# Rebalanced load queues, reordered start-up row maxima, output projection folded into an attention unit, and wider banking for the first expert's gate products

A Trainium2 kernel in raw Bass, reviewed for correctness before it was run.

## The reference

~~~python
import numpy as np
import jax
import jax.numpy as jnp
def _softmax(x, axis=-1):
    return jax.nn.softmax(x, axis=axis)
def _gelu(x):
    return jax.nn.gelu(x, approximate=True)
def _silu(x):
    return jax.nn.silu(x)
def _sigmoid(x):
    return jax.nn.sigmoid(x)
def _layernorm(x, axis=-1, eps=1e-05):
    m = jnp.mean(x, axis=axis, keepdims=True)
    v = jnp.var(x, axis=axis, keepdims=True)
    return (x - m) / jnp.sqrt(v + eps)
def _scatter_add(tgt, idx, src, axis=0):
    return tgt.at[idx].add(src)
def _segment_sum(src, seg, n):
    return jax.ops.segment_sum(src, seg, n)
kernel_name = 'mk_flamingo_gated_d1_seqx_r8_7691e2'
def setup_inputs(seed: int=0):
    np.random.seed(seed)
    _w = jnp.asarray
    def _rec_inputs():
        import jax
        import jax.numpy as jnp
        _rk = jax.random.key(seed)
        x = -0.0002928 + 1 * jax.random.normal(jax.random.fold_in(_rk, 1), (8, 56, 128), jnp.float32)
        _lenS = 56 - jax.random.randint(jax.random.fold_in(_rk, 7), (8,), 0, max(1, 56 // 4) + 1, jnp.int32)
        _lenS2 = 1500 - jax.random.randint(jax.random.fold_in(_rk, 8), (8,), 0, max(1, 1500 // 4) + 1, jnp.int32)
        _ctx_1024P = jax.random.normal(jax.random.fold_in(_rk, 11), (8, 16, 128), jnp.float32)
        _ctx_1024c = jax.random.dirichlet(jax.random.fold_in(_rk, 511), 0.3 * jnp.ones((16,), jnp.float32), (8, 1500))
        _ctx_1024t = jnp.einsum('bsk,bkd->bsd', _ctx_1024c, _ctx_1024P)
        _ctx_1024t = _ctx_1024t * jax.lax.rsqrt(jnp.mean(jnp.square(_ctx_1024t)) + 1e-12) * 0.953939
        ctx_1024 = 2.81802e-05 + 1.00001 * (_ctx_1024t + 0.3 * jax.random.normal(jax.random.fold_in(_rk, 611), (8, 1500, 128), jnp.float32))
        _g = jax.random.normal(jax.random.fold_in(_rk, 9001), (2, 1), jnp.float32)
        _g = jnp.sign(_g) * jnp.maximum(jnp.abs(_g), 1.0) + (_g == 0) * 1.0
        g_xattn = _g[0]
        g_ffn = _g[1]
        return (x, ctx_1024, g_xattn, g_ffn)
    x, ctx_1024, g_xattn, g_ffn = _rec_inputs()
    def _L0_xattn_setup():
        import jax, jax.numpy as jnp
        import numpy as np
        D_MODEL = 128
        N_HEADS = 16
        HEAD_DIM = D_MODEL // N_HEADS
        key = jax.random.key(seed)
        k1, k2, k3, k4, k5, k6 = jax.random.split(key, 6)
        B, T_q, T_kv = (4, 128, 512)
        s = 1.0 / np.sqrt(D_MODEL)
        return {'query': jax.random.normal(k1, (B, T_q, D_MODEL), dtype=jnp.float32), 'kv_source': jax.random.normal(k2, (B, T_kv, D_MODEL), dtype=jnp.float32), 'w_q': jax.random.normal(k3, (D_MODEL, D_MODEL), dtype=jnp.float32) * s, 'w_k': jax.random.normal(k4, (D_MODEL, D_MODEL), dtype=jnp.float32) * s, 'w_v': jax.random.normal(k5, (D_MODEL, D_MODEL), dtype=jnp.float32) * s, 'w_o': jax.random.normal(k6, (D_MODEL, D_MODEL), dtype=jnp.float32) * s}
    _L0_xattn_all = _L0_xattn_setup()
    _L0_xattn_in = {k: v for k, v in _L0_xattn_all.items() if k in ('w_q', 'w_k', 'w_v', 'w_o')}
    del _L0_xattn_all
    def _L0_ffn_setup():
        import jax, jax.numpy as jnp
        import numpy as np
        H = 128
        F = 512
        E = 8
        TOP_K = 2
        B, S = (1, 256)
        key = jax.random.key(seed)
        k0, k1, k2, k3 = jax.random.split(key, 4)
        hidden_states = jax.random.normal(k0, (B, S, H), dtype=jnp.float32)
        gate_w = jax.random.normal(k1, (E, H), dtype=jnp.float32) * 0.02
        gate_up_w = jax.random.normal(k2, (E, 2 * F, H), dtype=jnp.float32) * 0.02
        down_w = jax.random.normal(k3, (E, H, F), dtype=jnp.float32) * 0.02
        return {'hidden_states': hidden_states, 'gate_w': gate_w, 'gate_up_w': gate_up_w, 'down_w': down_w}
    _L0_ffn_all = _L0_ffn_setup()
    _L0_ffn_in = {k: v for k, v in _L0_ffn_all.items() if k in ('gate_w', 'gate_up_w', 'down_w')}
    del _L0_ffn_all
    return {'x': x, 'ctx_1024': ctx_1024, 'g_xattn': g_xattn, 'g_ffn': g_ffn, 'L0_xattn_w_q': _L0_xattn_in['w_q'], 'L0_xattn_w_k': _L0_xattn_in['w_k'], 'L0_xattn_w_v': _L0_xattn_in['w_v'], 'L0_xattn_w_o': _L0_xattn_in['w_o'], 'L0_ffn_gate_w': _L0_ffn_in['gate_w'], 'L0_ffn_gate_up_w': _L0_ffn_in['gate_up_w'], 'L0_ffn_down_w': _L0_ffn_in['down_w']}
def reference(x, ctx_1024, g_xattn, g_ffn, L0_xattn_w_q, L0_xattn_w_k, L0_xattn_w_v, L0_xattn_w_o, L0_ffn_gate_w, L0_ffn_gate_up_w, L0_ffn_down_w):
    import jax
    import jax.numpy as jnp
    def _L0_xattn_ref(query, kv_source, w_q, w_k, w_v, w_o):
        import jax, jax.numpy as jnp
        import numpy as np
        D_MODEL = 128
        N_HEADS = 16
        HEAD_DIM = D_MODEL // N_HEADS
        B, T_q, _ = query.shape
        T_kv = kv_source.shape[1]
        q = (query @ w_q.T).reshape(B, T_q, N_HEADS, HEAD_DIM)
        k = (kv_source @ w_k.T).reshape(B, T_kv, N_HEADS, HEAD_DIM)
        v = (kv_source @ w_v.T).reshape(B, T_kv, N_HEADS, HEAD_DIM)
        scale = HEAD_DIM ** (-0.5)
        attn = jax.nn.softmax(jnp.einsum('bqhd,bkhd->bhqk', q, k) * scale, axis=-1)
        out = jnp.einsum('bhqk,bkhd->bqhd', attn, v).reshape(B, T_q, D_MODEL)
        return out @ w_o.T
    def _L0_ffn_ref(hidden_states, gate_w, gate_up_w, down_w):
        import jax, jax.numpy as jnp
        import numpy as np
        H = 128
        F = 512
        E = 8
        TOP_K = 2
        B, S = (1, 256)
        b, s, h = hidden_states.shape
        x = hidden_states.reshape(-1, h)
        router_logits = x @ gate_w.T
        probs = jax.nn.softmax(router_logits.astype(jnp.float32), axis=-1)
        topw, sel = jax.lax.top_k(probs, TOP_K)
        topw = topw / jnp.sum(topw, axis=-1, keepdims=True)
        topw = topw.astype(x.dtype)
        combine = jnp.sum(jax.nn.one_hot(sel, E, dtype=x.dtype) * topw[..., None], axis=1)
        gu = jnp.einsum('th,efh->etf', x, gate_up_w)
        gate, up = (gu[..., :F], gu[..., F:])
        hact = up * jax.nn.gelu(gate, approximate=False)
        expert_out = jnp.einsum('etf,ehf->eth', hact, down_w)
        out = jnp.einsum('eth,te->th', expert_out, combine)
        return out.reshape(b, s, h)
    x = x + jnp.tanh(g_xattn[0]) * _L0_xattn_ref(_layernorm(x, axis=-1), ctx_1024, L0_xattn_w_q, L0_xattn_w_k, L0_xattn_w_v, L0_xattn_w_o)
    x = x + jnp.tanh(g_ffn[0]) * _L0_ffn_ref(_layernorm(x, axis=-1), L0_ffn_gate_w, L0_ffn_gate_up_w, L0_ffn_down_w)
    return x
_drawn_inputs = setup_inputs
def setup_inputs(seed=0):
    import zlib
    import numpy as np
    out = dict(_drawn_inputs(seed))
    spreads = {}
    factors = {'L0_ffn_gate_w': 8.0, 'L0_ffn_gate_up_w': 7.562, 'L0_ffn_down_w': 7.538}
    for name, (base, spread) in spreads.items():
        noise = np.random.default_rng([zlib.crc32(name.encode()), seed]).standard_normal(out[name].shape)
        drawn = base * np.exp(spread * noise) if base else spread * noise
        out[name] = jnp.asarray(drawn.astype(out[name].dtype))
    for name, factor in factors.items():
        out[name] = (out[name] * factor).astype(out[name].dtype)
    return out
~~~

## The kernel before

This version passed the check below.

Parts that the change does not touch are left out, as marked.

~~~python
from contextlib import ExitStack
import concourse.bass as bass
from concourse import mybir
B, TQ, D = 8, 56, 128
TK = 1500
H, HD = 16, 8
E, F = 8, 512
EPS = 1e-5
SCALE = HD ** -0.5
TOK = B * TQ
NR = 4
RT = TOK // NR
KT = -(-TK // 128)
LAST = TK - 128 * (KT - 1)
KPAD = 128 * KT
NCH = 3
CK = 512
PARTS = [(0, CK), (CK, TK - CK)]
G, GC = 4, 4 * TQ
NP, PC = 8, 2 * TQ
SC = H * TQ
VP = 17
VW = VP * (NP - 1) + 32
HP = NP // 2
MR = 96
KR = MR + 2 * HP
MOVES = 16 * 3
NU = 2 * B
RUN = 4
RUNS = KT // RUN
FIRST_EXP = 3
FIRST_NORM = 3
UM = NCH * HP
AHEAD = UM // 2
RING = UM + 3
RING0 = UM + AHEAD + 3
TAIL = 7
NB = 3
FT = F // 128
OWN = (NR - 1) * RT
COMB_MADE = 11
def chunk(n):
    return CK * n, min(CK, TK - CK * n)
def max_product(n, first):
    if first and n < HP:
        return n, 0
# ... lines 47 to 49 left out
def flamingo_block(nc, x, ctxT, g_attn, g_ffn, wqT, wkT, wvT, wo, gwT, guT, dnT, out):
    f32, f32r = mybir.dt.float32, mybir.dt.float32r
    ALU, ACT, AX = mybir.AluOpType, mybir.ActivationFunctionType, mybir.AxisListType
    with ExitStack() as stack:
        def sb(name, shape, dt=f32):
            return stack.enter_context(nc.sbuf_tensor(name, shape, dt))
        def pb(name, shape):
            return stack.enter_context(nc.psum_tensor(name, shape, f32))
        def sem(name):
            return stack.enter_context(nc.semaphore(name))
# ... lines 60 to 113 left out
        GATE, UP, DOWN = range(3)
# ... lines 115 to 128 left out
        score_ps = pb("score_ps", [128, 3, 512])
        max_ps = pb("max_ps", [128, 3, 512])
        o_ps = pb("o_ps", [128, 512])
        misc_ps = pb("misc_ps", [128, 512])
        q_banks = [max_ps[:, 0, :], max_ps[:, 1, :], o_ps[:, :], misc_ps[:, :]]
        token_banks = [misc_ps[:, D * r:D * r + D] for r in range(NR)]
        xT_ps = max_ps[:, 1, :]
        gate_banks = [score_ps[:, 0, :], score_ps[:, 1, :]]
        up_banks = [score_ps[:, 2, :], misc_ps[:, :], max_ps[:, 2, :]]
        out_banks = gate_banks + up_banks[0:2]
        x_loaded, wo_loaded, ffn_loaded, g_loaded = map(sem, ("x_loaded", "wo_loaded", "ffn_loaded", "g_loaded"))
        wk_loaded, wq_loaded, wv_loaded = map(sem, ("wk_loaded", "wq_loaded", "wv_loaded"))
        ctx_begun = [sem("ctx_begun0"), sem("ctx_begun1")]
        ctx_loaded = [sem("ctx_loaded0"), sem("ctx_loaded1")]
        kx_begun = [sem("kx_begun0"), sem("kx_begun1")]
        kx_loaded = [[sem(f"kx_loaded{u}{g}") for g in range(2)] for u in range(4)]
        consts, mask_ready, select_all, cleared, pool_step = map(sem, ("consts", "mask_ready", "select_all", "cleared", "pool_step"))
        scratch_ready = sem("scratch_ready")
        var_ready, rstd_ready, xn_ready, xT_done, xT_saved = map(sem, ("var_ready", "rstd_ready", "xn_ready", "xT_done", "xT_saved"))
# ... lines 148 to 195 left out
            for row, src in ((0, k_high), (1, k_low), (2, k_high)):
                eng.dma_start(kx[32 * row:32 * row + 32, 2 * par + h, g, start:start + size].bitcast(f32),
                              src[r:r + 32, par, start:start + size].bitcast(f32)).then_inc(landed, 16)
        @block.sync
        def _(sp):
            def move_unit(par, h):
                for g in range(2):
                    move_keys(sp, par, h, g, (0, TK), kx_loaded[2 * par + h][g])
            sp.dma_start(x_sb[:, :, :], x).then_inc(x_loaded, 16)
            sp.dma_start(wk_sb[:, :], wkT).then_inc(wk_loaded, 16)
            sp.dma_start(ctx_sb[:, 0, 0:CK], ctxT[0][:, 0:CK]).then_inc(ctx_begun[0], 16)
            sp.dma_start(ctx_sb[:, 0, CK:2 * CK], ctxT[0][:, CK:2 * CK]).then_inc(ctx_begun[1], 16)
            sp.dma_start(ctx_sb[:, 0, 2 * CK:TK], ctxT[0][:, 2 * CK:TK]).then_inc(ctx_loaded[0], 16)
            sp.dma_start(ctx_sb[:, 1, 0:TK], ctxT[1]).then_inc(ctx_loaded[1], 16)
            sp.wait_ge(k_low_saved, 1)
            for g in range(2):
                move_keys(sp, 0, 0, g, PARTS[0], kx_begun[g])
            sp.wait_ge(k_low_saved, NCH)
            for g in range(2):
                move_keys(sp, 0, 0, g, PARTS[1], kx_loaded[0][g])
            move_unit(0, 1)
            sp.wait_ge(v_done, NCH)
            sp.dma_start(ctx_sb[:, 0, 0:TK], ctxT[2]).then_inc(ctx_loaded[0], 16)
            sp.wait_ge(k_low_saved, 2 * NCH)
            move_unit(1, 0)
            move_unit(1, 1)
            sp.dma_start(wo_sb[:, :, :], wo).then_inc(wo_loaded, 16)
            def body(i, par, ctx_next=True):
                b = batch(i, par)
                if ctx_next:
                    sp.wait_ge(v_done, NCH * (b + 2))
                    sp.dma_start(ctx_sb[:, 1 - par, 0:TK], ctxT[b + 3]).then_inc(ctx_loaded[1 - par], 16)
                sp.wait_ge(k_low_saved, NCH * (b + 3))
                sp.wait_ge(scores_done, KT * (2 * b + 1))
                move_unit(par, 0)
                sp.wait_ge(scores_done, KT * (2 * b + 2))
                move_unit(par, 1)
                load_expert(b)
            def load_expert(e):
                sp.dma_start(gu_sb[:, e, :], guT[:, e, :]).then_inc(ffn_loaded, 16)
                sp.dma_start(dn_sb[:, e, :, :], dnT[:, e, :, :]).then_inc(ffn_loaded, 16)
            with sp.Fori(0, 2) as i:
                body(i, 0)
# ... lines 239 to 241 left out
            for e in range(B - 2, E):
                load_expert(e)
            sp.wait_ge(out_ready, NR)
            sp.dma_start(out, out_sb[:, :, :]).then_inc(stored, 16)
            sp.wait_ge(stored, 16)
        @block.gpsimd
        def _(pool):
# ... lines 249 to 315 left out
            ones_rows(3)
            def normalise(i, par, h, turn=RING + RUN):
                u = unit(i, par, h)
                half = "p (s c) -> p s c"
                pool.wait_ge(max_taken, ring(u, turn) + 1)
                nc.gpsimd.tensor_tensor(o_norm[:, i, 2 * h:2 * h + 2, par, :],
                                        o_sb[:, PC * h:PC * h + PC].rearrange(half, s=2),
                                        inv_den[:, PC * h:PC * h + PC].rearrange(half, s=2), ALU.mult
                                        ).then_inc(o_norm_ready, 1)
            def body(i, par):
                b = batch(i, par)
# ... lines 327 to 335 left out
            with pool.Fori(0, B // 2 - 1) as i:
                body(i, 0)
                body(i, 1)
            pool.wait_ge(scores_done, KT * (NU - 4) + 1)
            stage(B - 1, 1, 1)
            normalise(3, 0, 0)
            def weights_rest(kind, e, par, made):
                pool.wait_ge(weights_high, made)
                nc.gpsimd.tensor_tensor(weight_parts[:, kind, par, 1, :], weights_of(kind, e),
                                        weight_parts[:, kind, par, 0, :].bitcast(f32), ALU.subtract
                                        ).then_inc(weights_low, 1)
            def split_weights(kind, e, made):
                nc.gpsimd.tensor_copy(weight_parts[:, kind, e, 0, :], weights_of(kind, e)).then_inc(weights_high, 1)
                weights_rest(kind, e, e, made)
            def select(e, par):
                nc.gpsimd.tensor_copy(expert_now[:, par, :], expert_sel[:, e, :].bitcast(f32)).then_inc(select_ready, 1)
            pool.wait_ge(ffn_loaded, 16 * (1 + 2 * E))
            pool.wait_ge(scores_done, KT * (NU - 2))
            split_weights(GATE, 0, 1)
            normalise(3, 0, 1)
            pool.wait_ge(nm_step, 3 * NU)
            split_weights(GATE, 1, 2)
            pool.wait_ge(var_ready, 2)
# ... lines 359 to 381 left out
                weights_rest(UP, e + 1, 1 - par, e + 16)
            with pool.Fori(0, 2) as i:
                expert(i, 0)
                expert(i, 1)
            expert(2, 0)
            last_expert(2, 1)
            last_expert(3, 0)
        @block.scalar
        def _(act):
            act.dma_start(wq_sb[:, :, :], wqT).then_inc(wq_loaded, 16)
            act.dma_start(wv_sb[:, :], wvT).then_inc(wv_loaded, 16)
            act.dma_start(gates[:, 0:1], g_attn.partition_broadcast(128)).then_inc(g_loaded, 16)
            act.dma_start(gates[:, 1:2], g_ffn.partition_broadcast(128)).then_inc(g_loaded, 16)
            act.dma_start(gw_sb[:, :], gwT).then_inc(ffn_loaded, 16)
            act.wait_ge(scratch_ready, 1)
            nc.scalar.activation(scratch[:, :], scratch[:, :], ACT.Exp).then_inc(exp_done, FIRST_EXP)
            def k_copy(b, par, n, bank, whole=True):
                start, size = chunk(n)
                act.wait_ge(k_done, NCH * b + n + 1)
                nc.scalar.activation(k_high[:, par, start:start + size], bank[:, 0:size], ACT.Copy
                                     ).then_inc(k_saved, 1 if whole else 2)
                if whole:
                    nc.scalar.activation(k_full[:, start:start + size], bank[:, 0:size], ACT.Copy).then_inc(k_saved, 1)
            def keys_moved(i, par):
                for h in range(2):
                    for g in range(2):
                        act.wait_ge(kx_loaded[2 * par + h][g], MOVES * (i + 1))
            def v_copy(b, par, n):
                act.wait_ge(v_done, 3 * b + n + 1)
                dst = v_sb[:, par, 4 * n:4 * n + 4, 0:VP * NP].rearrange("k t (p c) -> k t p c", p=NP)[:, :, :, 0:16]
                src = misc_ps[:, :].rearrange("k (t p c) -> k t p c", t=4, p=NP)
                nc.scalar.activation(dst, src, ACT.Copy).then_inc(v_saved, 1)
            def exp_tile(i, par, h, t):
                act.wait_ge(scores_done, KT * unit(i, par, h) + t + 1)
                nc.scalar.activation(probs[:, (KT * h + t) % 8, :], score_ps[:, t % 3, 0:SC // 2],
                                     ACT.Exp, scale=SCALE).then_inc(exp_done, 1)
            def o_copy(i, par, h):
                u = unit(i, par, h)
                act.wait_ge(o_norm_ready, u + FIRST_NORM - 1)
                act.wait_ge(pv_done, RUNS * (u + 1))
                nc.scalar.activation(o_sb[:, PC * h:PC * h + PC], o_ps[:, PC * h:PC * h + PC], ACT.Copy
                                     ).then_inc(o_saved, 1)
            def q_copy(g):
                act.wait_ge(q_done, g + 1)
                nc.scalar.activation(q_parts[:, g, :], q_banks[g][0:MR, 0:TOK], ACT.Copy).then_inc(q_high_saved, 1)
            k_copy(0, 0, 0, score_ps[:, 0, :], whole=False)
            act.wait_ge(xT_done, 1)
            nc.scalar.activation(xnT[:, :], misc_ps[:, 0:TOK], ACT.Copy).then_inc(xT_saved, 1)
            k_copy(0, 0, 1, score_ps[:, 1, :], whole=False)
# ... lines 431 to 435 left out
            for g in (2, 3):
                nc.scalar.activation(q_full[g - 2], q_banks[g][64:MR, 0:TOK], ACT.Copy).then_inc(q_full_saved, 1)
            act.wait_ge(cleared, 2)
            for n in range(NCH):
                v_copy(0, 0, n)
            act.wait_ge(g_loaded, 32)
            nc.scalar.activation(tanh_g[:, :], gates[:, :], ACT.Tanh).then_inc(tanh_ready, 1)
            act.wait_ge(q_rest_saved, 2)
            for n in range(NCH):
                k_copy(1, 1, n, score_ps[:, n, :])
            v_copy(1, 1, 0)
            def evacuate(i, par, h, c):
# ... lines 448 to 450 left out
                elif h == 1 and c == 2:
                    act.wait_ge(pv_done, RUNS * (2 * b + 1) + 1)
                    v_copy(b + 2, par, 0)
                else:
                    if h == 0:
                        keys_moved(i, par)
                    k_copy(b + 2, par, (c + 1) % NCH, misc_ps)
            def attention(i, par, h, jobs=(0, 1, 2)):
                for c in range(RUNS):
                    for t in range(RUN * c, RUN * c + RUN):
# ... lines 461 to 474 left out
                exp_tile(3, 1, 1, t)
                if t == 2:
                    o_copy(3, 1, 0)
            o_copy(3, 1, 1)
            act.wait_ge(xT_done, 2)
            nc.scalar.activation(xnT[:, 0:OWN], xT_ps[:, 0:OWN], ACT.Copy).then_inc(xT_saved, 1)
            nc.scalar.activation(x_high[:, 0:OWN], xT_ps[:, 0:OWN], ACT.Copy).then_inc(xT_saved, 1)
            def weights_copy(kind, e, par):
                nc.scalar.activation(weight_parts[:, kind, par, 0, :], weights_of(kind, e), ACT.Copy).then_inc(weights_high, 1)
            def gelu(e, par, j):
                act.wait_ge(gate_done, FT * e + j + 1)
                nc.scalar.activation(gelu_sb[:, par, j, :], gate_banks[j % 2][:, 0:TOK], ACT.Gelu).then_inc(gelu_ready, 1)
            act.wait_ge(ffn_loaded, 16 * (1 + 2 * E))
            act.wait_ge(xT_done, 3)
            nc.scalar.activation(xnT[:, OWN:TOK], xT_ps[:, OWN:TOK], ACT.Copy).then_inc(xT_saved, 1)
            nc.scalar.activation(x_high[:, OWN:TOK], xT_ps[:, OWN:TOK], ACT.Copy).then_inc(xT_saved, 1)
            act.wait_ge(router_step, 2)
            nc.scalar.activation(pr[:, :, :], logits[:, :, :], ACT.Exp).then_inc(logits_exp, 1)
            nc.scalar.activation(scratch[:, :], tanh_g[:, 0:1], ACT.Gelu)
            act.wait_ge(pv_done, RUNS * NU)
            for n in range(2 * FT):
                if n == FT:
                    weights_copy(GATE, 2, 0)
                gelu(n // FT, n // FT, n % FT)
            act.wait_ge(combT_done, 1)
            nc.scalar.activation(combT, max_ps[0:16, 1, 0:TOK], ACT.Copy).then_inc(combT_saved, 1)
            def expert(i, par, split_gate=True):
                e = batch(i, par)
                def next_gelu(j):
                    gelu(e + 2, par, j)
                for j in range(FT):
                    act.wait_ge(hact_full, FT * e + j + 1)
                    nc.scalar.activation(hact_parts[:, j, 0, :], hact[:, j, :], ACT.Copy).then_inc(hact_high, 1)
                    if j == 1:
# ... lines 509 to 522 left out
            weights_copy(UP, E - 1, 1)
            act.wait_ge(down_done, E * FT)
            nc.scalar.activation(yT, o_ps[:, 0:TOK], ACT.Copy).then_inc(y_saved, 1)
        @block.vector
        def _(dve):
            ln = [0]
            def layer_norm(src, turn, first, end, between=None):
                for r in range(first, end):
                    nc.vector.bn_stats(stats[:, r, :], src[:, r, :]).then_inc(ln_step, 1)
# ... lines 532 to 538 left out
                                        ).then_inc(var_ready, 1)
                if between:
                    between()
                dve.wait_ge(rstd_ready, turn)
                for r in range(first, end):
                    nc.vector.tensor_scalar(xn[:, r, :], src[:, r, :], mean_var[:, r, 0:1], rstd[:, r:r + 1],
                                            ALU.subtract, ALU.mult).then_inc(xn_ready, 1)
            def attended(turn, first, end):
                for r in range(first, end):
                    dve.wait_ge(wo_done, turn - 1)
                    nc.vector.scalar_tensor_tensor(x1[:, r, :], token_banks[r][0:RT, :], tanh_g[0:RT, 0:1],
                                                   x_sb[:, r, :], ALU.mult, ALU.add).then_inc(x1_ready, 1)
                dve.wait_ge(x1_ready, end)
                layer_norm(x1, turn, first, end)
            def k_rest(b, n, bank):
                start, size = chunk(n)
                dve.wait_ge(k_saved, 2 * (NCH * b + n + 1))
                nc.vector.tensor_tensor(k_low[:, 0, start:start + size], bank[:, 0:size],
                                        k_high[:, 0, start:start + size].bitcast(f32), ALU.subtract
                                        ).then_inc(k_low_saved, 1)
            def take_max(turn, bank, n, first=False, turns=1):
                p, c = max_product(n, first)
                size = chunk(c)[1]
                dve.wait_ge(max_done, turn + 1)
                nc.vector.reduce_max(part_max[:, p, c:c + 1], max_ps[0:PC, bank, 0:size],
                                     AX.X).then_inc(max_taken, turns)
            def negate_max(v, taken):
# ... lines 566 to 572 left out
                dve.wait_ge(nm_step, 3 * v + 3)
            def max_rows(turn, bank, par, h, turns=1):
                dve.wait_ge(max_done, turn + 1)
                dst = qx[MR:KR, par, 2 * h:2 * h + 2, :].rearrange("r g (p c) -> r (g p) c", p=2)
                full = [2 * HP, HP, PC]
                nc.vector.tensor_tensor(dst, bc(max_ps[0:2 * HP, bank, 0:PC].unsqueeze(1), full),
                                        bc(pair_mask[:, :].unsqueeze(2), full), ALU.mult).then_inc(max_taken, turns)
            def invert(u, h, turn, bank):
                dve.wait_ge(o_norm_ready, u + FIRST_NORM - 1)
                dve.wait_ge(max_done, turn + 1)
                nc.vector.reciprocal(inv_den[:, PC * h:PC * h + PC], max_ps[:, bank, 0:PC]).then_inc(max_taken, 1)
            nc.vector.memset(blank, 0.0).then_inc(blank_ready, 1)
            nc.vector.memset(scratch[:, :], 0.0).then_inc(scratch_ready, 1)
            nc.vector.memset(ctx_sb[:, 0, TK:KPAD], 0.0).then_inc(o_norm_ready, 1)
            nc.vector.memset(ctx_sb[:, 1, TK:KPAD], 0.0).then_inc(o_norm_ready, FIRST_NORM - 1)
            nc.vector.memset(o_sb[:, PC:2 * PC], 1.0).then_inc(o_saved, 1)
            values = v_sb[:, :, :, 0:VP * NP].rearrange("k a t (p c) -> k (a t) p c", p=NP)
# ... lines 590 to 607 left out
            q_rest(1)
            k_rest(0, 2, score_ps[:, 2, :])
            dve.wait_ge(mask_ready, 1)
            dve.wait_ge(q_low_saved, 2)
            block_diagonal(nc.vector, 0, 0, 0).then_inc(qx_ready, 1)
            for n in range(UM):
                take_max(n, n % 3, n, first=True)
            negate_max(0, UM)
            take_max(UM, 0, 0)
            take_max(UM + 1, 1, 1)
            max_rows(UM + 2, 2, 0, 0)
            for n in range(2, AHEAD):
                take_max(UM + 1 + n, (1 + n) % 3, n, turns=3 if n == AHEAD - 1 else 1)
            def attention(i, par, h, after=True):
                u = unit(i, par, h)
                for n in range(RUN):
                    take_max(ring(u, n), n % 3, AHEAD + n)
                invert(u - 1, 1 - h, ring(u, RUN), RUN % 3)
                for n in (5, 6):
                    take_max(ring(u, n), n % 3, AHEAD + n - 1)
# ... lines 628 to 647 left out
            invert(NU - 1, 1, ring(NU - 2, TAIL + 2), (TAIL + 2) % 3)
            dve.wait_ge(max_taken, ring(NU - 2, TAIL + 2) + 1)
            nc.vector.tensor_tensor(o_norm[:, NR - 1, 2:4, 1, :], o_sb[:, PC:2 * PC].rearrange("p (s c) -> p s c", s=2),
                                    inv_den[:, PC:2 * PC].rearrange("p (s c) -> p s c", s=2), ALU.mult
                                    ).then_inc(o_norm_ready, 1)
            def x_rest(first, end, saved):
                dve.wait_ge(xT_saved, saved)
                nc.vector.tensor_tensor(x_low[:, first:end], xnT[:, first:end], x_high[:, first:end].bitcast(f32),
# ... lines 656 to 699 left out
            def expert(i, par):
                e = batch(i, par)
                def product(j):
                    gated, multiplied = counts(dve, FT * e + j + 1, FT * e + j + 1)
                    dve.wait_ge(gelu_ready, gated)
                    dve.wait_ge(up_done, multiplied)
                    nc.vector.tensor_tensor(hact[:, j, :], up_banks[j % NB][:, 0:TOK], gelu_sb[:, par, j, :],
# ... lines 707 to 745 left out
        def _(pe):
# ... lines 747 to 750 left out
            def v_project(par, n):
                for k in range(4):
                    t = 4 * n + k
                    last = nc.tensor.matmul(misc_ps[:, 128 * k:128 * k + 128], ctx_sb[:, par, 128 * t:128 * t + 128],
                                            wv_sb[:, :], start=True, stop=True)
                last.then_inc(v_done, 1)
            def scores(i, par, h, t, rows=0):
                if t == 0:
                    pe.wait_ge(max_taken, rows)
                    pe.wait_ge(kx_ones, 2 * par + h + 1)
                pe.wait_ge(exp_done, KT * unit(i, par, h) + t + FIRST_EXP - 2)
                m = 128 if t < KT - 1 else LAST
                for g in range(2):
                    last = nc.tensor.matmul(score_ps[0:m, t % 3, GC * g:GC * g + GC],
                                            kx[0:KR, 2 * par + h, g, 128 * t:128 * t + m],
                                            qx[0:KR, par, 2 * h + g, :], start=True, stop=True)
                last.then_inc(scores_done, 1)
            def next_bank(turn):
                pe.wait_ge(max_taken, turn - 2)
            def max_scores(i, par, h, n, turn, bank, first=False, turns=1):
                v, slot = unit(i, par, h), 2 * par + h
                p, c = max_product(n, first)
# ... lines 773 to 782 left out
            def attend(i, par, h, q):
# ... lines 784 to 787 left out
                for t in range(RUN * q, RUN * q + RUN):
                    m = 128 if t < KT - 1 else LAST
                    for j in range(HP):
                        p = HP * h + j
                        last = nc.tensor.matmul(o_ps[32 * j:32 * j + 32, PC * h:PC * h + PC],
                                                v_sb[0:m, par, t, VP * p:VP * p + 32],
                                                probs[0:m, (KT * h + t) % 8, PC * j:PC * j + PC],
                                                start=(t == 0), stop=(t == KT - 1), skip_group_check=True)
                last.then_inc(pv_done, 1)
            def transpose_max(v, turn, bank, turns=1):
                pe.wait_ge(nm_step, 3 * (v + 1))
                next_bank(turn)
                nc.tensor.matmul(max_ps[0:2 * HP, bank, 0:PC],
                                 neg_max_parts[:, :, :].bitcast(f32).rearrange("t a p -> t (a p)"),
                                 ident[0:PC, 0:PC], start=True, stop=True).then_inc(max_done, turns)
            def denominators(u, h, turn, bank):
                pe.wait_ge(o_saved, u + 2)
                next_bank(turn)
                nc.tensor.matmul(max_ps[:, bank, 0:PC], den_sel[:, :], o_sb[:, PC * h:PC * h + PC], start=True, stop=True
                                 ).then_inc(max_done, 1)
            def project(i, par, h, c):
                b = batch(i, par)
                if h == 0 and c < 2:
# ... lines 811 to 823 left out
            for _ in range(3):
                nc.tensor.matmul(misc_ps[:, :], blank[:, 0:128], blank, start=True, stop=True)
            pe.wait_ge(wk_loaded, 16)
            pe.wait_ge(ctx_begun[0], 16)
            k_project(0, 0, 0, score_ps[:, 0, :])
            pe.wait_ge(ident_ready, 1)
            for r in range(NR):
                pe.wait_ge(xn_ready, r + 1)
                last = nc.tensor.matmul(misc_ps[:, RT * r:RT * r + RT], xn[:, r, :], ident[0:RT, 0:RT],
                                        start=True, stop=True)
            last.then_inc(xT_done, 1)
            pe.wait_ge(ctx_begun[1], 16)
            k_project(0, 0, 1, score_ps[:, 1, :])
# ... lines 837 to 849 left out
            for n in range(UM):
                if n < HP and n % 2 == 0:
                    pe.wait_ge(kx_begun[n // 2], MOVES)
                if n >= HP and n % 4 == 0:
                    pe.wait_ge(kx_loaded[0][n // 8], MOVES)
                max_scores(0, 0, 0, n, n, n % 3, first=True)
                if n in (2, 4, 6):
                    if n == 2:
                        pe.wait_ge(q_full_saved, 2)
                    else:
                        pe.wait_ge(v_saved, n // 2 - 1)
                    v_project(0, n // 2 - 1)
                if n in (7, 9, 11):
                    if n == 7:
                        pe.wait_ge(ctx_loaded[1], 16)
                        pe.wait_ge(k_low_saved, NCH)
                    k_project(1, 1, n // 2 - 3, score_ps[:, n // 2 - 3, :])
            max_scores(0, 0, 1, 0, UM, 0)
            max_scores(0, 0, 1, 1, UM + 1, 1)
            pe.wait_ge(v_saved, NCH)
            v_project(1, 0)
            transpose_max(0, UM + 2, 2)
            for n in range(2, AHEAD):
                max_scores(0, 0, 1, n, UM + 1 + n, (1 + n) % 3, turns=3 if n == AHEAD - 1 else 1)
            pe.wait_ge(k_saved, 4 * NCH)
            pe.wait_ge(consts, 1)
            def attention(i, par, h, rows, jobs=(0, 1, 2), after=True):
                u = unit(i, par, h)
                u1, u2 = ahead(i, par, h, 1), ahead(i, par, h, 2)
                def next_max(n, turn):
                    max_scores(*u1, n, ring(u, turn), turn % 3)
                def later_max(n, turn):
                    if after:
                        max_scores(*u2, n, ring(u, turn), turn % 3)
                def job(c):
                    if c in jobs:
                        project(i, par, h, c)
                scores(i, par, h, 0, rows)
                next_max(6, 0)
                scores(i, par, h, 1)
                next_max(7, 1)
                scores(i, par, h, 2)
                next_max(8, 2)
                scores(i, par, h, 3)
                next_max(9, 3)
                denominators(u - 1, 1 - h, ring(u, RUN), RUN % 3)
# ... lines 896 to 907 left out
                    transpose_max(u + 1, ring(u, 9), 0, turns=2)
                else:
                    transpose_max(u + 1, ring(u, TAIL), TAIL % 3)
                attend(i, par, h, 1)
                for t in range(2 * RUN, KT):
                    scores(i, par, h, t)
                    later_max(t - 6, t + 3)
                job(2)
                attend(i, par, h, 2)
            def project_out(first, end):
                for r in range(first, end):
                    for n in range(4):
                        last = nc.tensor.matmul(token_banks[r][0:RT, :], o_norm[:, r, n, :, :].rearrange("p b c -> p (b c)"),
                                                wo_sb[:, n, :], start=(n == 0), stop=(n == 3))
                last.then_inc(wo_done, 1)
            def transpose_tokens(first, end, ready):
                for r in range(first, end):
                    pe.wait_ge(xn_ready, ready + r + 1)
                    last = nc.tensor.matmul(xT_ps[:, RT * r:RT * r + RT], xn[:, r, :], ident[0:RT, 0:RT],
                                            start=True, stop=True)
                last.then_inc(xT_done, 1)
            def rows_of(i, par, h):
                return ring(unit(i, par, h) - 1, 9) + 1
            with pe.Fori(0, B // 2 - 1) as i:
                for par in range(2):
                    for h in range(2):
                        attention(i, par, h, rows_of(i, par, h))
            attention(3, 0, 0, rows_of(3, 0, 0), jobs=(0, 1))
            attention(3, 0, 1, rows_of(3, 0, 1), jobs=())
            pe.wait_ge(v_saved, NCH * B)
            pe.wait_ge(wo_loaded, 16)
            pe.wait_ge(o_norm_ready, FIRST_NORM + 2 * (B - 2))
            project_out(0, NR - 1)
            def last_scores(h, first, end):
                for t in range(first, end):
                    scores(3, 1, h, t, rows_of(3, 1, 0) if h == 0 else ring(NU - 2, TAIL) + 1)
            def last_max(n, turn):
                max_scores(3, 1, 1, n, ring(NU - 2, turn), turn % 3)
            def keep_warm(times):
                for _ in range(times):
                    nc.tensor.matmul(o_ps[:, 0:128], den_sel[:, :], den_sel[:, :], start=True, stop=True)
            for t in range(RUN):
# ... lines 950 to 974 left out
            denominators(NU - 1, 1, ring(NU - 2, TAIL + 2), (TAIL + 2) % 3)
            def route(first, end):
                for r in range(first, end):
                    nc.tensor.matmul(max_ps[0:RT, 2, E * r:E * r + E], xnT[:, RT * r:RT * r + RT], gw_sb[:, :],
                                     start=True, stop=True).then_inc(logits_done, 1)
            keep_warm(2)
            pe.wait_ge(xT_saved, 2)
            pe.wait_ge(ffn_loaded, 16 * (1 + 2 * E))
            pe.wait_ge(max_taken, ring(NU - 2, TAIL + 1) + 1)
            route(0, NR - 1)
            pe.wait_ge(o_norm_ready, FIRST_NORM + NU)
            project_out(NR - 1, NR)
            keep_warm(6)
            transpose_tokens(NR - 1, NR, NR)
            pe.wait_ge(xT_saved, 4)
            route(NR - 1, NR)
            def product3(out, w_high, w_low, high, low, start=True, stop=True):
                nc.tensor.matmul(out, w_high, high, start=start, stop=False, skip_group_check=True)
                nc.tensor.matmul(out, w_high, low, start=False, stop=False, skip_group_check=True)
                return nc.tensor.matmul(out, w_low, high, start=False, stop=stop, skip_group_check=True)
            def parts(kind, par, j):
                return [weight_parts[:, kind, par, s, 128 * j:128 * j + 128] for s in range(2)]
            def gate(par, j):
                product3(gate_banks[j % 2][:, 0:TOK], *parts(GATE, par, j), x_high, x_low).then_inc(gate_done, 1)
            def spread_weight(e, par):
                pe.wait_ge(select_ready, e)
                pe.wait_ge(combT_saved, 1)
                nc.tensor.matmul(max_ps[:, par, 0:TOK], expert_now[:, par, :], combT, start=True, stop=True
                                 ).then_inc(bc_done, 1)
            def spread_first():
                pe.wait_ge(router_step, COMB_MADE)
                for r in range(NR):
                    last = nc.tensor.matmul(max_ps[:, 0, RT * r:RT * r + RT], bc(comb[:, r, 0:1], [RT, 128]),
                                            ident[0:RT, 0:RT], start=True, stop=True)
                last.then_inc(bc_done, 1)
            pe.wait_ge(x_split, 2)
            for n in range(2 * FT):
                if n % FT == 0:
                    pe.wait_ge(weights_low, n // FT + 1)
                if n >= 2:
                    pe.wait_ge(gelu_ready, n - 1)
                gate(n // FT, n % FT)
                if n == 1:
                    keep_warm(6)
                if n == 4:
                    spread_first()
            pe.wait_ge(comb_ready, 1)
            for r in range(NR):
                last = nc.tensor.matmul(max_ps[0:16, 1, RT * r:RT * r + RT],
                                        comb_parts[:, r, :, :].bitcast(f32).rearrange("t a e -> t (a e)"),
                                        ident[0:RT, 0:RT], start=True, stop=True)
            last.then_inc(combT_done, 1)
            pe.wait_ge(zeros_ready, 1)
            nc.tensor.matmul(o_ps[:, 0:TOK], zeros, x_high, start=True, stop=False, skip_group_check=True)
# ... lines 1029 to 1033 left out
            def expert(i, par):
                e = batch(i, par)
                def next_gate(j):
                    pe.wait_ge(gelu_ready, FT * (e + 2) + j - 1)
                    gate(par, j)
                def down(j):
# ... lines 1040 to 1043 left out
                pe.wait_ge(xe_ready, tokens)
                pe.wait_ge(weights_low, made)
                for j in range(FT):
                    up(e, par, j)
                pe.wait_ge(weights_low, 3 * e + 5)
                for j in range(FT):
                    next_gate(j)
# ... lines 1051 to 1060 left out
            for e in (E - 2, E - 1):
                pe.wait_ge(xe_ready, e + 1)
                pe.wait_ge(weights_low, 2 * E - 1 + e)
                for j in range(FT):
                    up(e, e % 2, j)
# ... lines 1066 to 1073 left out
def kernel(x, ctx_1024, g_xattn, g_ffn, L0_xattn_w_q, L0_xattn_w_k, L0_xattn_w_v, L0_xattn_w_o,
# ... lines 1075 to 1078 left out
    layout = np.ascontiguousarray
    def heads_apart(rows):
        blocks = np.zeros((4, 32, 4, D), np.float32)
        for s in range(2):
# ... lines 1083 to 1087 left out
    arrays = {
# ... lines 1089 to 1092 left out
        "wqT": layout(np.tile(np.asarray(L0_xattn_w_q).T.reshape(D, G, 1, 32), (1, 1, 3, 1)).reshape(D, G, MR)),
# ... lines 1094 to 1102 left out
    args = [nc.dram_tensor(f"in_{n}", a.shape, f32, kind="ExternalInput").ap() for n, a in arrays.items()]
    result = nc.dram_tensor("out_0", (RT, NR, D), f32, kind="ExternalOutput").ap()
# ... lines 1105 to 1108 left out
~~~

## The change

The change trims idle time at the kernel's start and tail. Small loads move between the SP and ACT queues so that the key weights arrive sooner, and the first unit's maximum row is written to `qx` earlier. The output projection of the first three token tiles runs inside attention unit 13 instead of after it, signalled tile by tile. The first expert's four gate products get four separate PSUM banks, so the PE need not wait for each Gelu.

~~~diff
--- before.py
+++ after.py
@@ -134,8 +134,9 @@
         token_banks = [misc_ps[:, D * r:D * r + D] for r in range(NR)]
         xT_ps = max_ps[:, 1, :]
         gate_banks = [score_ps[:, 0, :], score_ps[:, 1, :]]
         up_banks = [score_ps[:, 2, :], misc_ps[:, :], max_ps[:, 2, :]]
+        first_banks = gate_banks + up_banks[0:2]
         out_banks = gate_banks + up_banks[0:2]
         x_loaded, wo_loaded, ffn_loaded, g_loaded = map(sem, ("x_loaded", "wo_loaded", "ffn_loaded", "g_loaded"))
         wk_loaded, wq_loaded, wv_loaded = map(sem, ("wk_loaded", "wq_loaded", "wv_loaded"))
         ctx_begun = [sem("ctx_begun0"), sem("ctx_begun1")]
@@ -201,13 +202,15 @@
             def move_unit(par, h):
                 for g in range(2):
                     move_keys(sp, par, h, g, (0, TK), kx_loaded[2 * par + h][g])
             sp.dma_start(x_sb[:, :, :], x).then_inc(x_loaded, 16)
-            sp.dma_start(wk_sb[:, :], wkT).then_inc(wk_loaded, 16)
             sp.dma_start(ctx_sb[:, 0, 0:CK], ctxT[0][:, 0:CK]).then_inc(ctx_begun[0], 16)
             sp.dma_start(ctx_sb[:, 0, CK:2 * CK], ctxT[0][:, CK:2 * CK]).then_inc(ctx_begun[1], 16)
             sp.dma_start(ctx_sb[:, 0, 2 * CK:TK], ctxT[0][:, 2 * CK:TK]).then_inc(ctx_loaded[0], 16)
             sp.dma_start(ctx_sb[:, 1, 0:TK], ctxT[1]).then_inc(ctx_loaded[1], 16)
+            sp.dma_start(gates[:, 0:1], g_attn.partition_broadcast(128)).then_inc(g_loaded, 16)
+            sp.dma_start(gates[:, 1:2], g_ffn.partition_broadcast(128)).then_inc(g_loaded, 16)
+            sp.dma_start(gw_sb[:, :], gwT).then_inc(ffn_loaded, 16)
             sp.wait_ge(k_low_saved, 1)
             for g in range(2):
                 move_keys(sp, 0, 0, g, PARTS[0], kx_begun[g])
             sp.wait_ge(k_low_saved, NCH)
@@ -387,13 +390,11 @@
             last_expert(2, 1)
             last_expert(3, 0)
         @block.scalar
         def _(act):
+            act.dma_start(wk_sb[:, :], wkT).then_inc(wk_loaded, 16)
             act.dma_start(wq_sb[:, :, :], wqT).then_inc(wq_loaded, 16)
             act.dma_start(wv_sb[:, :], wvT).then_inc(wv_loaded, 16)
-            act.dma_start(gates[:, 0:1], g_attn.partition_broadcast(128)).then_inc(g_loaded, 16)
-            act.dma_start(gates[:, 1:2], g_ffn.partition_broadcast(128)).then_inc(g_loaded, 16)
-            act.dma_start(gw_sb[:, :], gwT).then_inc(ffn_loaded, 16)
             act.wait_ge(scratch_ready, 1)
             nc.scalar.activation(scratch[:, :], scratch[:, :], ACT.Exp).then_inc(exp_done, FIRST_EXP)
             def k_copy(b, par, n, bank, whole=True):
                 start, size = chunk(n)
@@ -480,23 +481,24 @@
             nc.scalar.activation(xnT[:, 0:OWN], xT_ps[:, 0:OWN], ACT.Copy).then_inc(xT_saved, 1)
             nc.scalar.activation(x_high[:, 0:OWN], xT_ps[:, 0:OWN], ACT.Copy).then_inc(xT_saved, 1)
             def weights_copy(kind, e, par):
                 nc.scalar.activation(weight_parts[:, kind, par, 0, :], weights_of(kind, e), ACT.Copy).then_inc(weights_high, 1)
-            def gelu(e, par, j):
+            def gelu(e, par, j, banks=gate_banks):
                 act.wait_ge(gate_done, FT * e + j + 1)
-                nc.scalar.activation(gelu_sb[:, par, j, :], gate_banks[j % 2][:, 0:TOK], ACT.Gelu).then_inc(gelu_ready, 1)
+                nc.scalar.activation(gelu_sb[:, par, j, :], banks[j % len(banks)][:, 0:TOK], ACT.Gelu).then_inc(gelu_ready, 1)
             act.wait_ge(ffn_loaded, 16 * (1 + 2 * E))
             act.wait_ge(xT_done, 3)
             nc.scalar.activation(xnT[:, OWN:TOK], xT_ps[:, OWN:TOK], ACT.Copy).then_inc(xT_saved, 1)
             nc.scalar.activation(x_high[:, OWN:TOK], xT_ps[:, OWN:TOK], ACT.Copy).then_inc(xT_saved, 1)
             act.wait_ge(router_step, 2)
             nc.scalar.activation(pr[:, :, :], logits[:, :, :], ACT.Exp).then_inc(logits_exp, 1)
             nc.scalar.activation(scratch[:, :], tanh_g[:, 0:1], ACT.Gelu)
             act.wait_ge(pv_done, RUNS * NU)
-            for n in range(2 * FT):
-                if n == FT:
-                    weights_copy(GATE, 2, 0)
-                gelu(n // FT, n // FT, n % FT)
+            for j in range(FT):
+                gelu(0, 0, j, first_banks)
+            for j in range(FT):
+                gelu(1, 1, j)
+            weights_copy(GATE, 2, 0)
             act.wait_ge(combT_done, 1)
             nc.scalar.activation(combT, max_ps[0:16, 1, 0:TOK], ACT.Copy).then_inc(combT_saved, 1)
             def expert(i, par, split_gate=True):
                 e = batch(i, par)
@@ -544,9 +546,9 @@
                     nc.vector.tensor_scalar(xn[:, r, :], src[:, r, :], mean_var[:, r, 0:1], rstd[:, r:r + 1],
                                             ALU.subtract, ALU.mult).then_inc(xn_ready, 1)
             def attended(turn, first, end):
                 for r in range(first, end):
-                    dve.wait_ge(wo_done, turn - 1)
+                    dve.wait_ge(wo_done, r + 1)
                     nc.vector.scalar_tensor_tensor(x1[:, r, :], token_banks[r][0:RT, :], tanh_g[0:RT, 0:1],
                                                    x_sb[:, r, :], ALU.mult, ALU.add).then_inc(x1_ready, 1)
                 dve.wait_ge(x1_ready, end)
                 layer_norm(x1, turn, first, end)
@@ -613,10 +615,10 @@
             for n in range(UM):
                 take_max(n, n % 3, n, first=True)
             negate_max(0, UM)
             take_max(UM, 0, 0)
+            max_rows(UM + 2, 2, 0, 0)
             take_max(UM + 1, 1, 1)
-            max_rows(UM + 2, 2, 0, 0)
             for n in range(2, AHEAD):
                 take_max(UM + 1 + n, (1 + n) % 3, n, turns=3 if n == AHEAD - 1 else 1)
             def attention(i, par, h, after=True):
                 u = unit(i, par, h)
@@ -858,13 +860,13 @@
                         pe.wait_ge(q_full_saved, 2)
                     else:
                         pe.wait_ge(v_saved, n // 2 - 1)
                     v_project(0, n // 2 - 1)
-                if n in (7, 9, 11):
-                    if n == 7:
+                if n in (8, 10, 11):
+                    if n == 8:
                         pe.wait_ge(ctx_loaded[1], 16)
                         pe.wait_ge(k_low_saved, NCH)
-                    k_project(1, 1, n // 2 - 3, score_ps[:, n // 2 - 3, :])
+                    k_project(1, 1, (n - 7) // 2, score_ps[:, (n - 7) // 2, :])
             max_scores(0, 0, 1, 0, UM, 0)
             max_scores(0, 0, 1, 1, UM + 1, 1)
             pe.wait_ge(v_saved, NCH)
             v_project(1, 0)
@@ -872,19 +874,20 @@
             for n in range(2, AHEAD):
                 max_scores(0, 0, 1, n, UM + 1 + n, (1 + n) % 3, turns=3 if n == AHEAD - 1 else 1)
             pe.wait_ge(k_saved, 4 * NCH)
             pe.wait_ge(consts, 1)
-            def attention(i, par, h, rows, jobs=(0, 1, 2), after=True):
+            def attention(i, par, h, rows, jobs=(0, 1, 2), after=True, job=None):
                 u = unit(i, par, h)
                 u1, u2 = ahead(i, par, h, 1), ahead(i, par, h, 2)
                 def next_max(n, turn):
                     max_scores(*u1, n, ring(u, turn), turn % 3)
                 def later_max(n, turn):
                     if after:
                         max_scores(*u2, n, ring(u, turn), turn % 3)
-                def job(c):
-                    if c in jobs:
-                        project(i, par, h, c)
+                if job is None:
+                    def job(c):
+                        if c in jobs:
+                            project(i, par, h, c)
                 scores(i, par, h, 0, rows)
                 next_max(6, 0)
                 scores(i, par, h, 1)
                 next_max(7, 1)
@@ -913,13 +916,13 @@
                     scores(i, par, h, t)
                     later_max(t - 6, t + 3)
                 job(2)
                 attend(i, par, h, 2)
-            def project_out(first, end):
-                for r in range(first, end):
-                    for n in range(4):
-                        last = nc.tensor.matmul(token_banks[r][0:RT, :], o_norm[:, r, n, :, :].rearrange("p b c -> p (b c)"),
-                                                wo_sb[:, n, :], start=(n == 0), stop=(n == 3))
+            def project_out(r, normalised):
+                pe.wait_ge(o_norm_ready, normalised)
+                for n in range(4):
+                    last = nc.tensor.matmul(token_banks[r][0:RT, :], o_norm[:, r, n, :, :].rearrange("p b c -> p (b c)"),
+                                            wo_sb[:, n, :], start=(n == 0), stop=(n == 3))
                 last.then_inc(wo_done, 1)
             def transpose_tokens(first, end, ready):
                 for r in range(first, end):
                     pe.wait_ge(xn_ready, ready + r + 1)
@@ -932,13 +935,11 @@
                 for par in range(2):
                     for h in range(2):
                         attention(i, par, h, rows_of(i, par, h))
             attention(3, 0, 0, rows_of(3, 0, 0), jobs=(0, 1))
-            attention(3, 0, 1, rows_of(3, 0, 1), jobs=())
             pe.wait_ge(v_saved, NCH * B)
             pe.wait_ge(wo_loaded, 16)
-            pe.wait_ge(o_norm_ready, FIRST_NORM + 2 * (B - 2))
-            project_out(0, NR - 1)
+            attention(3, 0, 1, rows_of(3, 0, 1), job=lambda c: project_out(c, FIRST_NORM + 4 * (c + 1)))
             def last_scores(h, first, end):
                 for t in range(first, end):
                     scores(3, 1, h, t, rows_of(3, 1, 0) if h == 0 else ring(NU - 2, TAIL) + 1)
             def last_max(n, turn):
@@ -981,22 +982,22 @@
             pe.wait_ge(xT_saved, 2)
             pe.wait_ge(ffn_loaded, 16 * (1 + 2 * E))
             pe.wait_ge(max_taken, ring(NU - 2, TAIL + 1) + 1)
             route(0, NR - 1)
-            pe.wait_ge(o_norm_ready, FIRST_NORM + NU)
-            project_out(NR - 1, NR)
-            keep_warm(6)
+            project_out(NR - 1, FIRST_NORM + NU)
+            keep_warm(9)
             transpose_tokens(NR - 1, NR, NR)
+            keep_warm(2)
             pe.wait_ge(xT_saved, 4)
             route(NR - 1, NR)
             def product3(out, w_high, w_low, high, low, start=True, stop=True):
                 nc.tensor.matmul(out, w_high, high, start=start, stop=False, skip_group_check=True)
                 nc.tensor.matmul(out, w_high, low, start=False, stop=False, skip_group_check=True)
                 return nc.tensor.matmul(out, w_low, high, start=False, stop=stop, skip_group_check=True)
             def parts(kind, par, j):
                 return [weight_parts[:, kind, par, s, 128 * j:128 * j + 128] for s in range(2)]
-            def gate(par, j):
-                product3(gate_banks[j % 2][:, 0:TOK], *parts(GATE, par, j), x_high, x_low).then_inc(gate_done, 1)
+            def gate(par, j, banks=gate_banks):
+                product3(banks[j % len(banks)][:, 0:TOK], *parts(GATE, par, j), x_high, x_low).then_inc(gate_done, 1)
             def spread_weight(e, par):
                 pe.wait_ge(select_ready, e)
                 pe.wait_ge(combT_saved, 1)
                 nc.tensor.matmul(max_ps[:, par, 0:TOK], expert_now[:, par, :], combT, start=True, stop=True
@@ -1007,17 +1008,16 @@
                     last = nc.tensor.matmul(max_ps[:, 0, RT * r:RT * r + RT], bc(comb[:, r, 0:1], [RT, 128]),
                                             ident[0:RT, 0:RT], start=True, stop=True)
                 last.then_inc(bc_done, 1)
             pe.wait_ge(x_split, 2)
-            for n in range(2 * FT):
-                if n % FT == 0:
-                    pe.wait_ge(weights_low, n // FT + 1)
-                if n >= 2:
-                    pe.wait_ge(gelu_ready, n - 1)
-                gate(n // FT, n % FT)
-                if n == 1:
-                    keep_warm(6)
-                if n == 4:
+            pe.wait_ge(weights_low, 1)
+            for j in range(FT):
+                gate(0, j, first_banks)
+            pe.wait_ge(weights_low, 2)
+            for j in range(FT):
+                pe.wait_ge(gelu_ready, j + 1 if j < 2 else FT + j - 1)
+                gate(1, j)
+                if j == 1:
                     spread_first()
             pe.wait_ge(comb_ready, 1)
             for r in range(NR):
                 last = nc.tensor.matmul(max_ps[0:16, 1, RT * r:RT * r + RT],
~~~

## The check

The check is the build for the chip, then a run in the instruction-level simulator with its race detector on. The run must end, and the outputs must be finite and agree with the reference within bounds. The ways it can end:

A. it passes
B. a data race: two accesses to the same memory (SBUF, PSUM or DRAM) that nothing orders, a PSUM bank conflict among them
C. a semaphore race: a wait that different increments can meet, or an increment or clear that is not ordered with a wait and can change what the wait sees
D. deadlock or hang: instructions wait on each other for ever, whether the build finds the cycle, the simulator stops, or the run times out
E. NaN or inf turns up in an output or on the way
F. wrong values: finite, but they differ from the reference by more than the check allows
G. a read of memory that was never written or still holds another tile's data, or an access out of bounds
H. the build refuses the kernel: no space, an operand or instruction that the hardware rules do not allow, or a check of the builder such as low-precision accumulation
I. the chip stops the program with an error

## The review, before the run

**Least trusted: the start-up order on VectorE.** `UM = 12`, `AHEAD = 6`, and `max_ps` is a ring of three banks. The PE reuses a bank through `next_bank`, which is `pe.wait_ge(max_taken, turn - 2)`. That count proves turn `turn - 3` was read only if VectorE takes turns in order.

The old order was turn 12 (bank 0), turn 13 (bank 1), then `max_rows` for turn 14 (bank 2). The new order is `take_max(UM, 0, 0)`, `max_rows(UM + 2, 2, 0, 0)`, `take_max(UM + 1, 1, 1)`. `max_taken` now moves as follows:
- after turn 12: 13
- after `max_rows` of turn 14: 14
- after turn 13: 15

On the PE, `transpose_max(0, UM + 2, 2)` needs `max_taken >= 12`, which is reached, so there is no deadlock.
- n = 2 is turn 15 on bank 0 and needs 13. Turn 12 has been read, so this is safe.
- n = 3 is turn 16 on bank `(1 + 3) % 3 = 1` and needs 14. `max_rows` now supplies that 14 while `reduce_max` of turn 13 on bank 1 has not run.

The PE therefore writes `max_ps[.., 1, ..]` while VectorE reads the same columns and partitions. Both start on the same event, the completion of `max_rows`, so they also overlap in time.

The body of `max_scores` is not fully shown, but it receives `turn` and `next_bank` is the ring's rule. Nothing else visible on the PE depends on that `reduce_max`: `kx_loaded`, `qx_ready` and `v_saved` come from elsewhere. The later `next_bank` waits come after the offending write.

**Second doubtful place: `misc_ps` tokens.** `attended` now waits `wo_done, r + 1`, so the read of `token_banks[0]` is ordered only after tile 0. All four token slices share the `misc_ps` bank. The PE may still be writing tile 1 or 2 in the same quadrants. The Trainium skill's PSUM page counts disjoint columns of one bank and quadrant as a collision. Whether VectorE can arrive that early depends on omitted lines. The old single increment after three tiles ruled it out.

**Checked and safe.**
- Loads: `wk_loaded` 16, `g_loaded` 32 and `ffn_loaded` `16 * (1 + 2 * E)` keep their totals; only the issuing queue differs.
- `k_project(1, 1, ...)` at n = 8, 10, 11 gives `(n - 7) // 2` = 0, 1, 2, so every chunk and bank appears once.
- `project_out` waits `FIRST_NORM + 4 * (c + 1)` = 7, 11, 15. `o_norm_ready` starts at 3 and gains one per unit, so these are units 0–3, 0–7 and 0–11. Unit 11 is normalised from a turn of unit 12, before unit 13 needs it.
- `wo_done` reaches 4, and `attended` waits 1 to 4.
- `v_saved >= NCH * B` now precedes unit 13, so `misc_ps` is free of value copies before projection. ACT makes those copies during unit 12 and needs no scores of unit 13 for them.
- `job=None` with an inner `def job` simply rebinds a local name.
- `first_banks` is score 0, 1, 2 and misc. The last token read of `misc_ps` precedes `xn_ready`, then `transpose_tokens`, then the gates.
- `gate(1, j)` waits `gelu_ready` 1, 2, 5, 6. The first two free banks 0 and 1 from expert 0; the last two free them from expert 1. The wait for 6 also covers Gelu reads of score 2 and misc before `up` reuses them.
- `weights_copy(GATE, 2, 0)` runs later than before, still after the gates that read that slot. Expert 1's gates need only `weights_low >= 2`, so no cycle appears.
- Extra `keep_warm` calls write `o_ps` after `denominators(NU - 1, ...)` has waited for the last `o_copy`.
- Shapes, dtypes and the arithmetic of gates and projection do not change.

The maximum corrupted here only shifts the softmax, so values might survive. The race detector does not depend on that.

Chances: A 5%, B 87%, C 2%, D 2%, E 1%, F 1%, G 1%, H 0.5%, I 0.5%.

Forecast: B.

## The result

The version failed with a data race.

~~~text
PsumBankConflict: PSUM bank conflict (core 0): PE WRITE(max_ps) and the earlier DVE READ(max_ps) both use PSUM bank 4, partitions 0-31, and nothing orders them: the earlier instruction is DVE instruction #46 and engine PE is only synchronized with DVE instructions through #45. Two engines may not access one 2048-byte PSUM bank within the same 32-partition quadrant at the same time, reads included and whether or not their bytes overlap (here partitions 0-111 on DVE and 0-111 on PE): the bank is one single-ported RAM per partition and the hardware does not arbitrate. On trn2 the NEFF runs to completion and NRT reports TRAINIUM_NC_ERROR_TYPE_PSUM_COLLISION (NRT_EXEC_COMPLETED_WITH_ERR, code 1004), a colliding read can return corrupted data and a colliding Activation or DVE write is mostly dropped; measured for every pairing of a PE write, an Activation read or write and a DVE read or write in one block, clean across quadrants and across banks. Order the two with a semaphore wait, or put them on different banks. (neuron-cc's scheduler fences such pairs, in a pass concourse does not run; Tile serializes the accesses to each PSUM bank.)
Prior Instruction I-1417 : DVE TensorReduce wait:S[max_done]>=14 out=[dt.float32@part_max_set+1:[[12, 112], [1, 1]]] in=[dt.float32@max_ps_set+512:[[1536, 112], [1, 512]]] op=AluOpType.max axis=AxisListType.X  update:S[max_taken]++1
Current Instruction I-2124 :  PE Matmult wait:S[max_taken]>=14 out=[dt.float32@max_ps_set+512:[[1536, 112], [1, 512]]] in=[dt.float32r@kx_set+3072:[[12288, 96], [1, 512]], dt.float32r@qx_set+560:[[1792, 96], [1, 112]]] start_tensor_calc=True stop_tensor_calc=True tile_size=(128, 128) tile_position=(0, 0)  update:S[max_done]++1
~~~

## The repair

A later version passed the same check. Against the failing version:

~~~diff
--- before.py
+++ after.py
@@ -610,20 +610,20 @@
             q_rest(1)
             k_rest(0, 2, score_ps[:, 2, :])
             dve.wait_ge(mask_ready, 1)
             dve.wait_ge(q_low_saved, 2)
             block_diagonal(nc.vector, 0, 0, 0).then_inc(qx_ready, 1)
             for n in range(UM):
                 take_max(n, n % 3, n, first=True)
             negate_max(0, UM)
             take_max(UM, 0, 0)
+            take_max(UM + 1, 1, 1)
             max_rows(UM + 2, 2, 0, 0)
-            take_max(UM + 1, 1, 1)
             for n in range(2, AHEAD):
                 take_max(UM + 1 + n, (1 + n) % 3, n, turns=3 if n == AHEAD - 1 else 1)
             def attention(i, par, h, after=True):
                 u = unit(i, par, h)
                 for n in range(RUN):
                     take_max(ring(u, n), n % 3, AHEAD + n)
                 invert(u - 1, 1 - h, ring(u, RUN), RUN % 3)
                 for n in (5, 6):
                     take_max(ring(u, n), n % 3, AHEAD + n - 1)
~~~

## Why

`max_ps` is a ring of three banks that TensorE fills and VectorE empties, one bank per turn. `max_taken` is a bare count. TensorE's rule for reusing a bank is `pe.wait_ge(max_taken, turn - 2)`, which is meant to say "turn `turn - 3` has been read". The count says that for every turn when VectorE takes the turns in ring order.

The failing version puts `max_rows(UM + 2, 2, 0, 0)` before `take_max(UM + 1, 1, 1)`. With `UM = 12`, that takes turn 14 before turn 13. Turns 0 to 11 leave `max_taken` at 12, and then:

- `take_max(UM, 0, 0)`, turn 12, bank 0: 13.
- `max_rows(UM + 2, 2, 0, 0)`, turn 14, bank 2: 14.
- `take_max(UM + 1, 1, 1)`, turn 13, bank 1: 15.

On TensorE, the loop `for n in range(2, AHEAD)` issues turn `UM + 1 + n` into bank `(1 + n) % 3`. At n = 3 that is turn 16 into bank 1, and its wait is for 14. The increment of `max_rows` meets it, while turn 13 in bank 1 has not yet been read.

The tool's message matches this in each figure.

- The earlier instruction is a `TensorReduce` with `wait:S[max_done]>=14`, reading `max_ps_set+512`. `take_max` waits for `turn + 1`, so this is turn 13 on bank 1 of the ring. Its output `part_max_set+1` is the column for n = 1.
- The later one is a `Matmult` with `wait:S[max_taken]>=14`, writing `max_ps_set+512`. The wait gives turn 16, which is n = 3.
- "only synchronized with DVE instructions through #45" fits `max_rows` as #45, the instruction just before the reduce at #46.

Both are released by the same event. `max_rows` has already waited for `max_done` 15, so the reduce's own wait for 14 is met as soon as VectorE comes to it. The same completion brings `max_taken` to 14 for TensorE. The overlap is the likely timing rather than a rare one, though no timeline is shown.

The neighbouring turns are sound. Turn 15 (n = 2, bank 0) waits for 13, which turn 12 supplies. Turn 17 (n = 4, bank 2) waits for 15, which comes after all three reads in either order.

The repair moves one line: `take_max(UM + 1, 1, 1)` goes back before `max_rows(UM + 2, 2, 0, 0)`. The counts become 13 for turn 12, 14 for turn 13 and 15 for turn 14. The wait for 14 now proves that bank 1 has been read. This cures the fault, because the order the count assumes holds again. Every line of the repair belongs to the cure.

The rest of the change has nothing to do with the fault. The moved loads, `wo_done` per tile, the projection inside the attention unit, `first_banks`, the new places of `k_project` and the extra `keep_warm` calls all stay in the version that passed. That includes `dve.wait_ge(wo_done, r + 1)`, which the review also doubted. The check raised nothing there once the order was restored, though the lines that keep VectorE's read clear of TensorE's later tiles are partly left out.

The evidence does not settle whether the output would have been wrong. The check stopped at the conflict, and the value at risk is a maximum that shifts the softmax, a shift that cancels unless Exp overflows or its terms underflow.

## On a chip

It would do harm if the two overlap in time: the Trainium skill's page "PSUM — Partial Sum Buffer" reports that a TensorE write against a VectorE read in one bank and quadrant at the same time raises `PSUM_COLLISION`, ends the run with status 1004 and mostly gives the reader wrong data. By the code, the matmul also overwrites the very columns that the reduce still has to read. This was not run on a chip, and whether the two overlap there depends on timing, though one completion releases both.

## The review in hindsight

The review named the cause, the place and the letter. The deciding step was to write out `max_taken` after each VectorE instruction in the new order and then ask which turn supplies the 14 that TensorE's n = 3 write waits for: "`max_rows` now supplies that 14 while `reduce_max` of turn 13 on bank 1 has not run." The tool reported that same pair of instructions, on that bank and with that wait value.

It also checked the neighbouring waits, 12 for `transpose_max` and 13 for n = 2. That ruled out a deadlock at `transpose_max` and showed n = 2 to be safe; the review did not work out the wait for n = 4.

Its second doubt, the tokens in `misc_ps`, did not come true in the run of the repaired version, which keeps those lines. The review had said that this depended on lines left out, so it claimed no more than it could show.

## What to carry to other kernels

When a counting semaphore guards a ring of buffers, the count says how many slots were released, not which ones. Swapping two consumers that increment the same semaphore can break the reuse rule although no total changes and no wait is missing. After such a reordering, write out the count after each consumer and, for every producer wait, list the slots released by the time it is met and see that the slot about to be reused is among them. In PSUM, check this per bank and quadrant, since a read that merely overlaps a TensorE write there is already a fault.
